# A change to a kernel

A Trainium2 kernel in Tile. Each change is traced through the code before it is run; then its result is given, and at the end why.

## The inputs

From the reference program:

~~~python
kernel_name = 'mk_conv_preact_d2_conv_nhwc64_970ad4'
~~~

The reference program's inputs, by name, type and shape:

~~~text
x: float32 [1, 512, 512, 64]
L0_conv_src_mask: int32 [1, 512]
L0_conv_norm_scale: float32 [64]
L0_conv_norm_bias: float32 [64]
L0_conv_Wl: float32 [64, 128]
L0_conv_bl: float32 [128]
L0_conv_Wr: float32 [64, 128]
L0_conv_br: float32 [128]
L0_conv_Wlg: float32 [64, 128]
L0_conv_blg: float32 [128]
L0_conv_Wrg: float32 [64, 128]
L0_conv_brg: float32 [128]
L0_conv_Wog: float32 [64, 128]
L0_conv_bog: float32 [128]
L0_conv_out_norm_scale: float32 [128]
L0_conv_out_norm_bias: float32 [128]
L0_conv_Wo: float32 [128, 64]
L0_conv_bo: float32 [64]
L1_conv_src_mask: int32 [1, 512]
L1_conv_norm_scale: float32 [64]
L1_conv_norm_bias: float32 [64]
L1_conv_Wl: float32 [64, 128]
L1_conv_bl: float32 [128]
L1_conv_Wr: float32 [64, 128]
L1_conv_br: float32 [128]
L1_conv_Wlg: float32 [64, 128]
L1_conv_blg: float32 [128]
L1_conv_Wrg: float32 [64, 128]
L1_conv_brg: float32 [128]
L1_conv_Wog: float32 [64, 128]
L1_conv_bog: float32 [128]
L1_conv_out_norm_scale: float32 [128]
L1_conv_out_norm_bias: float32 [128]
L1_conv_Wo: float32 [128, 64]
L1_conv_bo: float32 [64]
~~~

## The kernel

This version passes the check below. Parts that the changes do not touch are left out, as marked.

~~~python
from contextlib import ExitStack
import concourse.bass as bass
import concourse.tile as tile
from concourse import mybir
from concourse._compat import with_exitstack
from concourse.masks import make_identity
F32 = mybir.dt.float32
I32 = mybir.dt.int32
AF = mybir.ActivationFunctionType
ALU = mybir.AluOpType
AX = mybir.AxisListType
PSUM = bass.MemoryType.PSUM
DRAM = bass.MemoryType.DRAM
P = 128
WIN = 4
NEAR = 2 * WIN + 1
S = 64
JC = 128
JW = 32
JU = 8
JQ = 4
NU = JC // JU
HB = 8
HA = 32
# ... lines 25 to 27 left out
_NAMES = [
    "src_mask", "norm_scale", "norm_bias", "Wl", "bl", "Wr", "br", "Wlg", "blg", "Wrg", "brg",
    "Wog", "bog", "out_norm_scale", "out_norm_bias", "Wo", "bo",
]
def col(v: bass.AP) -> bass.AP:
    return v.rearrange("(p o) -> p o", o=1)
def row(v: bass.AP) -> bass.AP:
    return v.rearrange("(o n) -> o n", o=1)
def mid(v: bass.AP, n: int) -> bass.AP:
    p, c = v.shape
    return v.unsqueeze(1).broadcast_to([p, n, c])
def last(v: bass.AP, n: int) -> bass.AP:
    p, c = v.shape
    return v.unsqueeze(2).broadcast_to([p, c, n])
class Block:
    def __init__(self, s: int, lo: int, hi: int):
        self.s, self.lo, self.hi, self.m = s, lo, hi, hi - lo
def row_blocks(n: int) -> list:
    step = S - 2 * WIN
    starts = list(range(0, n - S, step)) + [n - S]
    blocks, done = [], 0
    for s in starts:
        hi = S if s + S == n else S - WIN
        blocks.append(Block(s, done - s, hi))
        done = s + hi
    return blocks
@with_exitstack
def tile_two_banded_layers(
    ctx: ExitStack,
    tc: tile.TileContext,
    x: bass.AP,
    layers: list,
    out: bass.AP,
):
    nc = tc.nc
    _, L, _, D = x.shape
    H = layers[0]["Wl"].shape[1]
    x, out = x[0], out[0]
    G = D // 2
    blocks = row_blocks(L)
    LH = L // 2
    const = ctx.enter_context(tc.tile_pool(name="const", bufs=1))
    sm = ctx.enter_context(tc.tile_pool(name="sm", bufs=2))
    dram = ctx.enter_context(tc.tile_pool(name="dram", bufs=1, space=DRAM))
    ps2 = ctx.enter_context(tc.tile_pool(name="ps2", bufs=2, space=PSUM))
    first = ctx.enter_context(ExitStack())
# ... lines 74 to 80 stand in the diff
    make_identity(nc, ident)
    all_ones = const.tile([P, P], F32, name="all_ones")
    nc.vector.memset(all_ones, 1.0)
    ones_row = const.tile([1, P], F32, name="ones_row")
    nc.vector.memset(ones_row, 1.0)
    same = const.tile([P, D], F32, name="same")
    nc.vector.tensor_tensor(same, ident[:, :D], ident[:, D:], ALU.add)
    pair = const.tile([P, G], F32, name="pair")
    nc.vector.tensor_reduce(pair, same.rearrange("p (g t) -> p g t", t=2), AX.X, ALU.add)
    nc.vector.tensor_scalar(
        same.rearrange("p (g t) -> p g t", t=2), last(pair, 2), 1.0 / (2.0 * L * L), None, ALU.mult
# ... lines 92 to 96 left out
    def rsqrt(o: bass.AP, v: bass.AP, vec=nc.vector, e=nc.vector):
        p, n = v.shape
        t, u = (
            sm.tile([P, 3 * NB], F32, tag=f"rsqrt{i}", name="rsqrt", bufs=1)[:p, :n]
            for i in range(2)
        )
        vec.tensor_scalar(
            o.bitcast(I32), v.bitcast(I32), -0.5, float(0x5F3759DF), ALU.mult, ALU.add
# ... lines 105 to 107 left out
        e.tensor_scalar(u, t, -10.0 / 3.0, None, ALU.add)
        e.tensor_tensor(t, t, u, ALU.mult)
        e.tensor_scalar(t, t, 5.0, None, ALU.add)
        e.tensor_tensor(o, o, t, ALU.mult)
        e.tensor_tensor(t, o, o, ALU.mult)
        e.tensor_tensor(t, t, v, ALU.mult)
        e.tensor_scalar(t, t, -27.0 / 1024.0, 0.5625, ALU.mult, ALU.add)
        e.tensor_tensor(o, o, t, ALU.mult)
    PARTS = (
        ("right", 2 * H), ("left", 2 * H), ("gate", H), ("Wo", D), ("ob", 1), ("add", 2 * D),
        ("m", LH), ("m2", LH), ("near", NEAR * JQ),
    )
    n_pack = sum(n for _, n in PARTS)
    def views(pack: bass.AP) -> dict:
        r, at = {}, 0
# ... lines 123 to 147 stand in the diff
            return f[nm]
        f = {}
        load = nc.scalar.dma_start
        new("raw", [P, 5 * H])
        new("ns", [P, 1])
        new("nb", [P, 1])
        for e in range(2):
            part = slice(e * D, (e + 1) * D)
            for n, nm in enumerate(("r", "rg", "l", "lg", "og")):
                load(f["raw"][part, n * H : (n + 1) * H], w[f"W{nm}"])
            load(f["ns"][part], col(w["norm_scale"]))
            load(f["nb"][part], col(w["norm_bias"]))
        new("brow", [1, 5 * H])
        for n, nm in enumerate(("r", "rg", "l", "lg", "og")):
            load(f["brow"][:, n * H : (n + 1) * H], row(w[f"b{nm}"]))
        load(new("osc", [H, 1]), col(w["out_norm_scale"]))
        load(new("obr", [H, 1]), col(w["out_norm_bias"]))
        load(new("wo", [H, D]), w["Wo"])
# ... lines 166 to 182 stand in the diff
        nc.vector.tensor_scalar(brow, brow, 1.0 / D, None, ALU.mult)
        hb = tmp.tile([P, P], F32, tag="hb", name=f"hb{i}")
        nc.vector.tensor_scalar(hb, half, f["nb"], None, ALU.mult)
        aug = tmp.tile([P, 5 * H], F32, tag="aug", name=f"aug{i}")
        nc.vector.tensor_scalar(aug, raw, f["ns"], None, ALU.mult)
        for nm, lo, hi in (("right", 0, 2), ("left", 2, 4), ("gate", 4, 5)):
            lo, hi = lo * H, hi * H
            pm = one_bank()[:, : hi - lo]
            nc.tensor.matmul(pm, lhsT=half, rhs=aug[:, lo:hi], start=True, stop=True)
            pb = one_bank()[:, : hi - lo]
            nc.tensor.matmul(pb, lhsT=hb, rhs=raw[:, lo:hi], start=True, stop=False)
            nc.tensor.matmul(pb, lhsT=ones_row, rhs=brow[:, lo:hi], start=False, stop=True)
            nc.vector.tensor_tensor(r[nm], aug[:, lo:hi], pm, ALU.subtract)
            nc.vector.tensor_tensor(r[nm], r[nm], pb, ALU.add)
        osc = f["osc"]
        tiny = tmp.tile([H, 1], F32, tag="tiny", name=f"tiny{i}")
        nc.vector.tensor_tensor(tiny, osc, osc, ALU.mult)
        nc.vector.tensor_scalar(tiny, tiny, 1e-37, None, ALU.is_lt)
        keep_os = tmp.tile([H, 1], F32, tag="keep_os", name=f"keep_os{i}")
        nc.vector.tensor_scalar(keep_os, tiny, -1.0, 1.0, ALU.mult, ALU.add)
        nc.vector.tensor_tensor(osc, osc, keep_os, ALU.mult)
        nc.vector.tensor_scalar(tiny, tiny, 1e-18, None, ALU.mult)
        nc.vector.tensor_tensor(osc, osc, tiny, ALU.add)
        inv = tmp.tile([H, 1], F32, tag="inv", name=f"inv{i}")
        nc.vector.reciprocal(inv, osc)
        nc.vector.tensor_tensor(r["ob"], f["obr"], inv, ALU.mult)
        nc.vector.tensor_scalar(r["Wo"], f["wo"], osc, None, ALU.mult)
        pb = one_bank()
# ... lines 211 to 226 stand in the diff
        nc.tensor.matmul(pm[:, :L], lhsT=ones_row, rhs=mf, start=True, stop=True)
        for e in range(2):
            part = slice(e * S, (e + 1) * S)
            for o in range(2):
                nc.vector.tensor_copy(
                    r["m"][part].rearrange("p (n o k) -> p o n k", o=2, k=2)[:, o],
                    pm[part, e * LH : (e + 1) * LH].rearrange(
                        "p (n k o) -> p o n k", o=2, k=2
# ... lines 235 to 246 stand in the diff
    gb = const.tile([P, D], F32, name="gb")
    shift = const.tile([P, D], F32, name="shift")
    total = const.tile([P, G], F32, name="total")
    def group_affine(mean: bass.AP, var: bass.AP, pool):
        ve = pool.tile([P, D], F32, name="g_ve")
        nc.vector.tensor_scalar(ve, var, GN_EPS, None, ALU.add)
        rsqrt(ga, ve)
        nc.vector.scalar_tensor_tensor(gb, mean, -1.0, ga, ALU.mult, ALU.mult)
    def input_stats():
        flat = x.rearrange("h w c -> (h w) c").rearrange("(p n) c -> p n c", p=P)
        per = L * L // P
        nt = min(128, per)
        n_t = per // nt
        with tc.tile_pool(name="gnx", bufs=3) as gx, tc.tile_pool(name="gns", bufs=1) as gs:
            st = gs.tile([P, G, n_t, 6], F32, name="gn_st")
            for t in range(n_t):
                xt = gx.tile([P, nt, D], F32, name="gn_x")
                nc.sync.dma_start(xt, flat[:, t * nt : (t + 1) * nt, :])
                for g in range(G):
                    nc.vector.bn_stats(st[:, g, t, :], xt[:, :, 2 * g : 2 * g + 2])
            mv = gs.tile([P, G, 2], F32, name="gn_mv")
            for g in range(G):
                nc.vector.bn_aggr(mv[:, g, :], st[:, g, :, :].rearrange("p t s -> p (t s)"))
            pm = one_bank()
            mean = gs.tile([P, G], F32, name="gn_mean")
            nc.vector.tensor_copy(mean, mv[:, :, 0])
            nc.tensor.matmul(pm[:, :G], lhsT=all_ones, rhs=mean, start=True, stop=True)
            tot = total
            nc.vector.tensor_scalar(tot, pm[:, :G], 1.0 / P, None, ALU.mult)
            dev = gs.tile([P, G], F32, name="gn_dev")
            nc.vector.tensor_tensor(dev, mean, tot, ALU.subtract)
            nc.vector.tensor_tensor(dev, dev, dev, ALU.mult)
            nc.vector.tensor_tensor(dev, dev, mv[:, :, 1], ALU.add)
            pv = one_bank()
            nc.tensor.matmul(pv[:, :G], lhsT=all_ones, rhs=dev, start=True, stop=True)
            var = gs.tile([P, G], F32, name="gn_var")
            nc.vector.tensor_scalar(var, pv[:, :G], 1.0 / P, None, ALU.mult)
            mc = gs.tile([P, D], F32, name="gn_mc")
            vc = gs.tile([P, D], F32, name="gn_vc")
            spread(mc, tot)
            spread(vc, var)
            group_affine(mc, vc, gs)
# ... lines 289 to 310 stand in the diff
        def __getattr__(self, name: str):
            f = getattr(self.engine, name)
            return lambda *a, **k: tc.keep_in_program_order(f(*a, **k))
    class en:
# ... lines 315 to 336 stand in the diff
        if u.near is None:
            rows = slice(u.blk.s, u.blk.s + S)
# ... lines 339 to 357 stand in the diff
        z = u.z.rearrange("p (k t) c -> p k t c", t=2)
        m = u.mean.unsqueeze(3).broadcast_to([P, JU // 2, 2, D])
        en.gpsimd.tensor_tensor(z, z, m, ALU.subtract)
        en.gpsimd.tensor_tensor(u.z, u.z, last(u.rs, D), ALU.mult)
    def transposed(u: Unit):
        u.t = ztp.tile([P, JU // 2, P], F32, tag="zT", name="zT")
        pt = one_bank()
        for k in range(JU // 2):
            en.tensor.transpose(
                pt[:, k * P : (k + 1) * P],
                u.z[:, 2 * k : 2 * k + 2, :].rearrange("p j c -> p (j c)"), ident,
            )
        en.scalar.activation(u.t.rearrange("c k p -> c (k p)"), pt, AF.Identity, bias=1.0)
        if u.near is None:
            en.sync.dma_start(later[u.at], u.t)
    def place(k: int, e: int) -> int:
        return k // 2 * 4 + 2 * e + k % 2
    def projected(u: Unit, q: int, w: bass.AP):
        pr = two_banks().rearrange("p (e k h) -> p e k h", e=2, k=JQ // 2)
        for k in range(JQ // 2):
            for e in range(2):
                part = slice(e * D, (e + 1) * D)
                en.tensor.matmul(
                    pr[:, e, k, :], lhsT=u.t[part, q // 2 + k, :], rhs=w[part],
                    start=True, stop=True,
                )
        return pr
    def right(u: Unit, q: int, w: dict):
        pr = projected(u, q, w["right"]).rearrange("p e k h -> p (e k) h")
# ... lines 387 to 427 stand in the diff
        j0 = c % 2 * (JC - JW)
        R = RO[:, :, j0 : j0 + JC, :]
        pb = two_banks()
        ph = pb.rearrange("i (h j) -> i h j", j=JC)
        for turn in range(2):
            for h in range(HB // 2):
                for e in range(2):
                    part = slice(e * S, (e + 1) * S)
                    hh = (turn ^ e) * (HB // 2) + h
                    en.tensor.matmul(
                        ph[part, hh, :], lhsT=A[part, :, h0 % HA + hh],
                        rhs=R[part, (h0 + hh) // 2, :, hh % 2],
                        start=True, stop=True,
                    )
        q = HB // 4
        for n in range(2):
            o = R[:, h0 // 2 + n * q : h0 // 2 + (n + 1) * q]
            v = pb.rearrange("i (h t j) -> i h j t", t=2, j=JC)[:, n * q : (n + 1) * q]
            if on_scalar[n]:
                en.scalar.copy(o, v)
            else:
# ... lines 449 to 458 stand in the diff
        v = sm.tile([P, 3 * NB], F32, tag="var", name="var", bufs=1)[:, : ni + no]
        r = sm.tile([P, 3 * NB], F32, tag="rs", name="rs", bufs=3)[:, : ni + no]
        if ni:
            en.vector.tensor_scalar(
                v[:, :ni].rearrange("p (k t) -> p k t", t=2), sti[:, : ni // 2, 2::3],
                1.0 / D, LN_EPS, ALU.mult, ALU.add,
            )
            for n, u in enumerate(ins):
                u.rs = r[:, n * JU : (n + 1) * JU]
        if no:
            js = slice(outs[0].j, outs[0].j + no)
            vo = v[:, ni:]
            en.vector.scalar_tensor_tensor(
                vo.rearrange("p (k t) -> p k t", t=2), sto[:, :, 2::3], 1.0 / H,
                w["m2"][:, js].rearrange("p (k t) -> p k t", t=2), ALU.mult, ALU.mult,
            )
            en.vector.tensor_scalar(vo, vo, LN_EPS, None, ALU.add)
            nm = sm.tile([P, NB], F32, tag="nm", name="nm")[:, :no]
            en.vector.tensor_scalar(
                nm.rearrange("p (k t) -> p k t", t=2), sto[:, :, 1::3], -1.0, None, ALU.mult
            )
        rsqrt(r, v, en.vector, en.gpsimd)
        if no:
            ro = r[:, ni:]
            en.gpsimd.tensor_tensor(ro, ro, w["m"][:, js], ALU.mult)
            en.gpsimd.tensor_tensor(nm, nm, ro, ALU.mult)
            for n, o in enumerate(outs):
                o.rs, o.nm = ro[:, n * JU : (n + 1) * JU], nm[:, n * JU : (n + 1) * JU]
    def norm(o: Out):
# ... lines 488 to 494 stand in the diff
        o.t = ztg.tile([P, JU // 2, P], F32, tag="zg", name="zg")
        en.sync.dma_start(o.t, later[o.at])
    def gates(o: Out, w: dict):
        b = o.blk
        o.g = []
        pgs = [
            one_bank()[:, : 2 * JQ * b.m].rearrange("h (k p) -> h k p", p=b.m) for e in range(2)
        ]
        for e, pg in enumerate(pgs):
            part = slice(e * D, (e + 1) * D)
            en.tensor.matmul(
                pg, lhsT=w["gate"][part],
                rhs=o.t[part].rearrange("c k (e p) -> c (k e) p", e=2)[:, :, b.lo : b.hi],
                start=True, stop=True,
            )
        for pg in pgs:
            g = gp.tile([H, 2 * JQ * (S - WIN)], F32, tag="gate", name="gate")
            g = g[:, : 2 * JQ * b.m].rearrange("h (k p) -> h k p", p=b.m)
            en.scalar.activation(g, pg, AF.Sigmoid)
            o.g.append(g)
    def turned(o: Out, w: dict):
        b = o.blk
        o.zh = []
        for e in range(2):
            pt = one_bank()
            for k in range(JQ):
                en.tensor.transpose(
                    pt[:, k * P : (k + 1) * P], o.on[:, place(k, e), :], ident
                )
            zh = wk.tile([H, 2 * JQ * (S - WIN)], F32, tag="zh", name="zh")
            zh = zh[:, : 2 * JQ * b.m].rearrange("h (k p) -> h k p", p=b.m)
            en.vector.scalar_tensor_tensor(
                zh, pt.rearrange("h (k p) -> h k p", p=S)[:, :, b.lo : b.hi], w["ob"], o.g[e],
                ALU.add, ALU.mult,
            )
            o.zh.append(zh)
    def rows_of(v: bass.AP, o: Out, e: int):
        b, j = o.blk, e * LH + o.j
        return v[b.s + b.lo : b.s + b.hi, j : j + JU, :].rearrange("p (k t) c -> p k (t c)", t=2)
    def fetch(src: bass.AP, o: Out, w: dict, n: int):
        o.xr = XR[n % len(XR)]
        m = o.blk.m
        for e in range(2):
            en.sync.dma_start(o.xr[e * m : (e + 1) * m, :, : 2 * D], rows_of(src, o, e))
    def biased(o: Out, w: dict):
        m = o.blk.m
        f = o.xr[: 2 * m, :, : 2 * D]
        en.gpsimd.tensor_tensor(f, f, mid(w["add"][: 2 * m], JU // 2), ALU.add)
    def end(dst: bass.AP, o: Out, w: dict):
        m = o.blk.m
        po = one_bank()[: 2 * m, :].rearrange("i (j c) -> i j c", c=D)
        for k in range(JQ):
# ... lines 547 to 550 left out
                    rhs=w["Wo"], start=True, stop=True,
                )
        f = o.xr[: 2 * m, :, : 2 * D]
        en.vector.tensor_tensor(
            f, po.rearrange("i (k t) c -> i k (t c)", t=2), f, ALU.add
        )
        for e in range(2):
            en.sync.dma_start(rows_of(dst, o, e), o.xr[e * m : (e + 1) * m, :, : 2 * D])
    def sums(o: Out, first: bool, final: bool):
        m = o.blk.m
        for k in range(JU // 2):
            en.tensor.matmul(
# ... lines 563 to 569 stand in the diff
        own = NU - JW // JU
        units, outs, lefts, mixes, looks, slabs = {}, {}, {}, {}, {}, {}
        for c in range(n_chunks):
            b, t0 = blocks[c // per], (c + 1) * NU
            for k in range(NU):
# ... lines 575 to 581 stand in the diff
            for n in range(H // HB):
# ... lines 583 to 590 stand in the diff
        loads, affines, inners = {}, {}, {}
        count = [1, 1, 1, 2, 1, 1, 1, 2, 1, 0, 1, 1, 1, 0, 1, 1]
        ahead = {}
        done = -5 - NU
        for t in range(-7 - NU, n_chunks * NU):
            for _ in range(count[t % NU]):
                ahead[done + 7] = t
                done += 1
        for t in range(n_chunks * NU):
            for u in inputs(t):
# ... lines 601 to 610 stand in the diff
                fetch(src, outs[t + 1], w, t + 1)
            for c, h in slabs.get(t, []):
                A[c, h] = take_left(c // per, h)
            for o in looks.get(t, []):
                if sto is None:
                    sto = sm.tile([P, NB // 2, 6], F32, tag="sto", name="sto"), []
                st, os = sto
                for k in range(JU // 2):
# ... lines 619 to 625 stand in the diff
            for at, u in inners.get(t, []):
                key = at // 4
                if key not in sti:
                    sti[key] = sm.tile([P, 3 * NB // 4, 6], F32, tag="sti", name="sti", bufs=3), []
                st, us = sti[key]
                n = len(us) * (JU // 2)
                u.mean = st[:, n : n + JU // 2, 1::3]
                todo += [(u, st[:, n : n + JU // 2, :], k) for k in range(JU // 2)]
                us.append(u)
            for v in todo[: len(todo) // 2]:
                inner_stats(*v)
            if t in units:
# ... lines 638 to 645 stand in the diff
                transposed(u)
            if t in outs:
                turned(outs[t], w)
                biased(outs[t], w)
            for v in todo[len(todo) // 2 :]:
                inner_stats(*v)
            if t - 1 in outs:
                end(dst, outs[t - 1], w)
            if stats and t - 2 in outs:
                sums(outs[t - 2], t - 2 == first_t, t - 2 == last_t)
            if t % 4 == 1:
                st, us = sti.pop((t + 3) // 4, (None, []))
                so, os = sto or (None, [])
                sto = None
                if us or os:
                    solve(w, us, os, st, so)
            if t + 1 in outs:
                norm(outs[t + 1])
            for n, (c, h0) in enumerate(mixes.get(t, [])):
                mix(c, A[c, h0 // HA], h0, [True, n == 0])
    def mid_stats(sm):
        sums = sm.tile([P, 2], F32, tag="t_sums", name="t_sums")
        sq = sm.tile([P, P], F32, tag="t_sq", name="t_sq")
        nc.vector.tensor_copy(sums[:, 0:1], acc[:, 2 * D :])
        nc.vector.tensor_tensor(sq, acc[:, : 2 * D], ident, ALU.mult)
        nc.vector.tensor_reduce(sums[:, 1:2], sq, AX.X, ALU.add)
        rhs = sm.tile([P, 2, D], F32, tag="t_rhs", name="t_rhs")
        for i in range(2):
            nc.vector.tensor_scalar(rhs[:, i, :], same, sums[:, i : i + 1], None, ALU.mult)
        pm = one_bank()[:, : 2 * D]
        nc.tensor.matmul(
            pm, lhsT=all_ones, rhs=rhs.rearrange("p i c -> p (i c)"), start=True, stop=True
        )
        ev = sm.tile([P, 2 * D], F32, tag="t_ev", name="t_ev")
        nc.vector.tensor_copy(ev, pm)
        var = sm.tile([P, D], F32, tag="t_var", name="t_var")
        nc.vector.tensor_tensor(var, ev[:, :D], ev[:, :D], ALU.mult)
# ... lines 683 to 695 stand in the diff
    nc = _bacc.Bacc("TRN2", target_bir_lowering=False, num_devices=1)
    aps = {}
    for name in _INS:
        a = arrays[f"in_{name}_dram"]
        aps[name] = nc.dram_tensor(
            f"in_{name}_dram", a.shape, mybir.dt.from_np(a.dtype), kind="ExternalInput"
        ).ap()
    out = nc.dram_tensor("out_0_dram", aps["x"].shape, F32, kind="ExternalOutput").ap()
    layers = [{n: aps[f"L{i}_conv_{n}"] for n in _NAMES} for i in range(2)]
    with tile.TileContext(nc) as tc:
        tile_two_banded_layers(tc, aps["x"], layers, out)
# ... lines 707 to 714 left out
~~~

## The check

Each version is built for the chip and then run in the instruction-level simulator with its race detector on. The run must end, and the outputs must be finite and agree with the reference within bounds. A version can fail by a data race, a semaphore race, a deadlock, NaN or inf, wrong values, a read of memory that it has not written, or a refusal by the build. The simulator fills memory that was never written with NaN and refuses most reads of bytes that still belong to an earlier tile. Tile gives a tile its slot at its first write; tiles of one tag take their slots in the order in which the code first writes them, while other ready work may be reordered; a deadlock over slots is found when the kernel is built.

## Change 1, to the kernel above

~~~diff
--- before.py
+++ after.py
@@ -74,7 +74,7 @@
     ps = first.enter_context(tc.tile_pool(name="ps", bufs=3, space=PSUM))
     psa = first.enter_context(tc.tile_pool(name="psa", bufs=1, space=PSUM))
     mid_x = dram.tile([L, L, D], F32, name="mid_x")
-    slab = S * (S + 2) * HA
+    slab = S * (S + 2 * WIN) * HA
     size = H // HA * slab
     left_of = dram.tile([len(blocks), size], F32, name="left_of")
     ident = const.tile([P, P], F32, name="ident")
@@ -123,25 +123,16 @@
         for nm, n in PARTS:
             r[nm] = pack[:, at : at + n]
             at += n
-        r["near"] = r["near"].rearrange("p (d r) -> p d r", r=JQ)
         return r
-    def rectangles(i0: int, i1: int):
-        while i0 < i1:
-            q, r = divmod(i0, JQ)
-            if r or i1 - i0 < JQ:
-                n = min(JQ - r, i1 - i0)
-                yield q, q + 1, r, r + n
-                i0 += n
-            else:
-                n = (i1 - i0) // JQ
-                yield q, q + n, 0, JQ
-                i0 += n * JQ
-    def near_rows(d: int):
-        return max(0, -d), L - max(0, d)
-    def strided(v: bass.AP, at: int, q: int, r: int, step: int, n: int) -> bass.AP:
-        return bass.AP(
-            tensor=v.tensor, offset=v.offset + at, ap=[[JQ * step, q], [step, r], [1, n]]
-        )
+    def runs(n0: int, n1: int):
+        n = n0
+        while n < n1:
+            r, k = divmod(n, NEAR)
+            m = min(NEAR - k, n1 - n)
+            yield n - n0, r, k, m
+            n += m
+    def strided(v: bass.AP, at: int, *dims) -> bass.AP:
+        return bass.AP(tensor=v.tensor, offset=v.offset + at, ap=[list(d) for d in dims])
     def fetch_layer(i: int, w: dict, tmp) -> dict:
         def new(nm: str, shape: list, dt=F32):
             f[nm] = tmp.tile(shape, dt, name=f"{nm}_{i}")
@@ -166,17 +157,12 @@
         load(new("bo", [1, D]), row(w["bo"]))
         load(new("mi", [1, L], I32), w["src_mask"])
         load(new("mq", [P, JQ], I32), w["src_mask"][0].rearrange("(q r) -> q r", r=JQ))
-        nc.gpsimd.memset(new("ci", [P, NEAR, JQ], I32), 0)
-        for k in range(NEAR):
-            d = k - WIN
-            for q0, q1, r0, r1 in rectangles(*near_rows(d)):
-                at = JQ * q0 + r0 + d
-                load(
-                    f["ci"][q0:q1, k, r0:r1],
-                    strided(w["src_mask"], at, q1 - q0, r1 - r0, 1, 1).rearrange(
-                        "q r o -> q (r o)"
-                    ),
-                )
+        nc.gpsimd.memset(new("ci", [P, JQ, NEAR], I32), 0)
+        load(f["ci"][1 : P - 1], strided(w["src_mask"], JQ - WIN, (JQ, P - 2), (1, JQ), (1, NEAR)))
+        m = w["src_mask"]
+        for r in range(JQ):
+            load(f["ci"][:1, r, WIN - r :], m[:, : NEAR - WIN + r])
+            load(f["ci"][P - 1 :, r, : NEAR - 1 - r], m[:, L - NEAR + 1 + r :])
         return f
     def solve_layer(i: int, f: dict, r: dict, tmp, half: bass.AP):
         raw, brow = f["raw"], f["brow"]
@@ -211,16 +197,6 @@
         nc.tensor.matmul(pb[:, :D], lhsT=ones_row, rhs=f["bo"], start=True, stop=True)
         add = r["add"].rearrange("p (t c) -> p t c", c=D)
         nc.vector.tensor_copy(add[:, 0, :], pb[:, :D])
-        if i == 0:
-            bias = tmp.tile([P, G], F32, name="bias")
-            nc.vector.tensor_reduce(
-                bias, add[:, 0, :].rearrange("p (g t) -> p g t", t=2), AX.X, ALU.add
-            )
-            nc.vector.scalar_tensor_tensor(bias, bias, 0.5, total, ALU.mult, ALU.add)
-            spread(shift, bias)
-        op = ALU.add if i else ALU.subtract
-        nc.vector.tensor_tensor(add[:, 0, :], add[:, 0, :], shift, op)
-        nc.vector.tensor_copy(add[:, 1, :], add[:, 0, :])
         mf = tmp.tile([1, L], F32, tag="mf", name=f"mf{i}")
         nc.vector.tensor_copy(mf, f["mi"])
         pm = one_bank()
@@ -235,12 +211,24 @@
                     )[:, o],
                 )
         nc.vector.tensor_tensor(r["m2"], r["m"], r["m"], ALU.mult)
-        near = r["near"]
-        nc.vector.tensor_copy(near, f["ci"])
-        nc.vector.tensor_tensor(near, near, near, ALU.mult)
+        nc.vector.tensor_copy(r["near"].rearrange("p (r k) -> p r k", k=NEAR), f["ci"])
         mq = tmp.tile([P, JQ], F32, tag="mqf", name=f"mqf{i}")
         nc.vector.tensor_copy(mq, f["mq"])
-        nc.vector.tensor_tensor(near, near, mid(mq, NEAR), ALU.mult)
+        nc.vector.tensor_tensor(mq, mq, mq, ALU.mult)
+        near = r["near"].rearrange("p (r k) -> p r k", k=NEAR)
+        nc.vector.tensor_tensor(near, near, last(mq, NEAR), ALU.mult)
+    def shifted(i: int, r: dict, tmp):
+        add = r["add"].rearrange("p (t c) -> p t c", c=D)
+        if i == 0:
+            bias = tmp.tile([P, G], F32, name="bias")
+            nc.vector.tensor_reduce(
+                bias, add[:, 0, :].rearrange("p (g t) -> p g t", t=2), AX.X, ALU.add
+            )
+            nc.vector.scalar_tensor_tensor(bias, bias, 0.5, total, ALU.mult, ALU.add)
+            spread(shift, bias)
+        op = ALU.add if i else ALU.subtract
+        nc.vector.tensor_tensor(add[:, 0, :], add[:, 0, :], shift, op)
+        nc.vector.tensor_copy(add[:, 1, :], add[:, 0, :])
     def spread(o: bass.AP, v: bass.AP):
         nc.vector.tensor_copy(o.rearrange("p (g t) -> p g t", t=2), last(v, 2))
     ga = const.tile([P, D], F32, name="ga")
@@ -289,22 +277,6 @@
     pack = const.tile([P, n_pack], F32, name="pack")
     spare = dram.tile([P, n_pack], F32, name="spare")
     w = views(pack)
-    with tc.tile_pool(name="setup", bufs=1) as tmp:
-        half = tmp.tile([P, P], F32, name="half")
-        nc.vector.memset(half, 0.0)
-        for e in range(2):
-            nc.vector.memset(half[e * D : (e + 1) * D, e * D : (e + 1) * D], 1.0 / D)
-        nothing = tmp.tile([P, S * (S + 2) // 2], F32, name="nothing")
-        nc.gpsimd.memset(nothing, 0.0)
-        got = [fetch_layer(i, v, tmp) for i, v in enumerate(layers)]
-        input_stats()
-        z = left_of.rearrange("b (p n) -> (b p) n", n=S * (S + 2) // 2)
-        for n in range(0, z.shape[0], P):
-            nc.sync.dma_start(z[n : n + P], nothing[: min(P, z.shape[0] - n)])
-        solve_layer(0, got[0], w, tmp, half)
-        later_pack = tmp.tile([P, n_pack], F32, name="later_pack")
-        solve_layer(1, got[1], views(later_pack), tmp, half)
-        nc.sync.dma_start(spare, later_pack)
     class InOrder:
         def __init__(self, engine):
             self.engine = engine
@@ -315,22 +287,9 @@
         tensor, vector, scalar, gpsimd, sync = map(
             InOrder, (nc.tensor, nc.vector, nc.scalar, nc.gpsimd, nc.sync)
         )
-    keep = ctx.enter_context(tc.tile_pool(name="keep", bufs=1))
-    RO = keep.tile([P, H // 2, 2 * JC - JW, 2], F32, name="RO")
-    XR = [keep.tile([P, JU // 2, 2 * D + 1], F32, name=f"XR{i}") for i in range(4)]
-    for t in XR:
-        nc.vector.memset(t, 1.0)
-    acc = psa.tile([P, 512], F32, name="acc")[:, : 2 * D + 1]
-    later = dram.tile([len(blocks) * LH // JU, P, JU // 2, P], F32, name="later")
     zp = ctx.enter_context(tc.tile_pool(name="zp", bufs=12))
-    ztp = ctx.enter_context(tc.tile_pool(name="ztp", bufs=3))
-    ztg = ctx.enter_context(tc.tile_pool(name="ztg", bufs=2))
-    lp = ctx.enter_context(tc.tile_pool(name="lp", bufs=2))
-    wk = ctx.enter_context(tc.tile_pool(name="wk", bufs=3))
-    onp = ctx.enter_context(tc.tile_pool(name="onp", bufs=1))
-    gp = ctx.enter_context(tc.tile_pool(name="gp", bufs=3))
     class Unit:
-        def __init__(self, at: int, blk: Block = None, j: int = 0, near: tuple = None):
+        def __init__(self, at: int, blk: Block = None, j: int = 0, near: int = None):
             self.at, self.blk, self.j, self.near = at, blk, j, near
     def load(src: bass.AP, u: Unit):
         u.z = zp.tile([P, JU, D], F32, tag="z", name="z")
@@ -339,19 +298,36 @@
             for e, j in enumerate((u.j, LH + u.j)):
                 en.sync.dma_start(u.z[e * S : (e + 1) * S], src[rows, j : j + JU, :])
             return
-        for n, k in enumerate(u.near):
-            z, d = u.z[:, n * JQ : (n + 1) * JQ, :], k - WIN
-            i0, i1 = near_rows(d)
-            for q0, q1, r0, r1 in rectangles(i0, i1):
-                at = ((JQ * q0 + r0) * (L + 1) + d * L) * D
+        spans = [(0, u.near, u.near + JU)]
+        if u.near + JU > NEAR * JQ:
+            spans = [(o, u.near, u.near + JQ) for o in range(0, JU, JQ)]
+        for o0, n0, n1 in spans:
+            for o, r, k, m in runs(n0, n1):
+                z = u.z[:, o0 + o : o0 + o + m, :].rearrange("q m c -> q (m c)")
+                at, q0, q1 = r * (L + 1) + k - WIN, 0, P
+                pieces = []
+                if r == 0 and k < WIN:
+                    q0, g = 1, min(m, WIN - k)
+                    pieces = [(0, 0, g, 0), (0, g, m, at + g)]
+                if r == JQ - 1 and k + m > WIN + 1:
+                    q1, g = P - 1, max(0, WIN + 1 - k)
+                    end = (P - 1) * JQ * (L + 1) + at
+                    pieces = [(P - 1, 0, g, end), (P - 1, g, m, L * L - m)]
                 en.sync.dma_start(
-                    z[q0:q1, r0:r1, :], strided(src, at, q1 - q0, r1 - r0, (L + 1) * D, D)
+                    z[q0:q1],
+                    strided(
+                        src, (q0 * JQ * (L + 1) + at) * D, (JQ * (L + 1) * D, q1 - q0), (1, m * D)
+                    ),
                 )
-            for q0, q1, r0, r1 in (*rectangles(0, i0), *rectangles(i1, L)):
-                en.sync.dma_start(z[q0:q1, r0:r1, :], src[0:1, : r1 - r0, :])
-    def affine(u: Unit):
-        en.gpsimd.tensor_tensor(u.z, u.z, mid(ga, JU), ALU.mult)
-        en.gpsimd.tensor_tensor(u.z, u.z, mid(gb, JU), ALU.add)
+                for q, g0, g1, a in pieces:
+                    if g0 < g1:
+                        en.sync.dma_start(
+                            z[q : q + 1, g0 * D : g1 * D],
+                            strided(src, a * D, (D, 1), (1, (g1 - g0) * D)),
+                        )
+    def affine(u: Unit, engine):
+        engine.tensor_tensor(u.z, u.z, mid(ga, JU), ALU.mult)
+        engine.tensor_tensor(u.z, u.z, mid(gb, JU), ALU.add)
     def inner_stats(u: Unit, st: bass.AP, k: int):
         en.vector.bn_stats(st[:, k, :], u.z[:, 2 * k : 2 * k + 2, :].rearrange("p t c -> p c t"))
     def inner_norm(u: Unit):
@@ -387,41 +363,45 @@
         sg = wk.tile([P, JQ, H], F32, tag="sg", name="sg")
         en.scalar.activation(sg, pr[:, :, H:], AF.Sigmoid)
         en.vector.tensor_tensor(
-            u.R[:, :, q : q + JQ, :],
+            RO[:, :, u.c + q : u.c + q + JQ, :],
             pr[:, :, :H].rearrange("p j (h t) -> p h j t", t=2),
             sg.rearrange("p j (h t) -> p h j t", t=2), ALU.mult,
         )
-    def left(u: Unit, n: int, w: dict):
-        k, q = u.near[n], n * JQ
+    def left(u: Unit, q: int, w: dict):
+        n0 = u.near + q
         pr = projected(u, q, w["left"])
         sg = wk.tile([P, JQ, H], F32, tag="sg", name="sg")
-        sv = sg.rearrange("p (k e) h -> p e k h", e=2)
-        en.scalar.activation(sv, pr[:, :, :, H:], AF.Sigmoid)
-        en.gpsimd.tensor_tensor(sg, sg, last(w["near"][:, k, :], H), ALU.mult)
-        en.vector.tensor_tensor(sv, pr[:, :, :, :H], sv, ALU.mult)
-        d = k - WIN
-        i0, i1 = near_rows(d)
-        for n, b in enumerate(blocks):
-            for q0, q1, r0, r1 in rectangles(max(i0, b.s + b.lo), min(i1, b.s + b.hi)):
-                i = JQ * q0 + r0 - b.s
-                at = n * size + ((i + d) * S + i) * HA
+        sl = sg.rearrange("p j h -> p (j h)").rearrange("p (s j x) -> p s j x", j=JQ, x=HA)
+        sv = sl.rearrange("p s (k e) x -> p e k s x", e=2)
+        for e in range(2):
+            en.scalar.activation(
+                sv[:, e], pr[:, e, :, H:].rearrange("p k (s x) -> p k s x", x=HA), AF.Sigmoid
+            )
+        near = w["near"][:, n0 : n0 + JQ].unsqueeze(1).unsqueeze(3)
+        en.gpsimd.tensor_tensor(sl, sl, near.broadcast_to([P, H // HA, JQ, HA]), ALU.mult)
+        for e in range(2):
+            en.vector.tensor_tensor(
+                sv[:, e], pr[:, e, :, :H].rearrange("p k (s x) -> p k s x", x=HA), sv[:, e],
+                ALU.mult,
+            )
+        for o, r, k, m in runs(n0, n0 + JQ):
+            for n, b in enumerate(blocks):
+                q0 = b.s // JQ
+                at = n * size + (r * (S + 2 * WIN + 1) + k) * HA
                 en.sync.dma_start(
-                    bass.AP(
-                        tensor=left_of.tensor, offset=left_of.offset + at,
-                        ap=[
-                            [JQ * (S + 1) * HA, q1 - q0], [(S + 1) * HA, r1 - r0],
-                            [slab, H // HA], [1, HA],
-                        ],
+                    strided(
+                        left_of, at, (JQ * (S + 2 * WIN + 1) * HA, S // JQ), (slab, H // HA),
+                        (1, m * HA),
                     ),
-                    sg[q0:q1, r0:r1, :].rearrange("q r (h x) -> q r h x", x=HA),
+                    sl[q0 : q0 + S // JQ, :, o : o + m, :].rearrange("q s j x -> q s (j x)"),
                 )
     def take_left(n: int, h: int) -> bass.AP:
         A = lp.tile([P, S, HA], F32, tag="A", name="A")
-        at = h * slab
+        at = n * size + h * slab + WIN * HA
         for e in range(2):
             en.sync.dma_start(
                 A[e * S : (e + 1) * S].rearrange("p i h -> p (i h)"),
-                left_of[n, at : at + S * S * HA].rearrange("(p x) -> p x", p=S),
+                strided(left_of, at, ((S + 2 * WIN) * HA, S), (1, S * HA)),
             )
         return A
     def mix(c: int, A: bass.AP, h0: int, on_scalar: list):
@@ -449,10 +429,11 @@
                 en.vector.tensor_copy(o, v)
     class Out:
         def __init__(self, blk: Block, u: Unit):
-            self.blk, self.at, self.j, self.RO = blk, u.at, u.j, u.R
+            self.blk, self.at, self.j, self.c = blk, u.at, u.j, u.c
     def out_stats(o: Out, st: bass.AP, k: int):
         en.vector.bn_stats(
-            st[:, k, :], o.RO[:, :, 2 * k : 2 * k + 2, :].rearrange("p h j t -> p h t j")
+            st[:, k, :],
+            RO[:, :, o.c + 2 * k : o.c + 2 * k + 2, :].rearrange("p h j t -> p h t j"),
         )
     def solve(w: dict, ins: list, outs: list, sti, sto):
         ni, no = len(ins) * JU, len(outs) * JU
@@ -488,7 +469,7 @@
         o.on = onp.tile([P, JU, H], F32, tag="on", name="on")
         for j in range(JU):
             en.scalar.activation(
-                o.on[:, j, :].rearrange("p (h t) -> p h t", t=2), o.RO[:, :, j, :],
+                o.on[:, j, :].rearrange("p (h t) -> p h t", t=2), RO[:, :, o.c + j, :],
                 AF.Identity, bias=o.nm[:, j : j + 1], scale=o.rs[:, j : j + 1],
             )
     def recall(o: Out):
@@ -563,7 +544,7 @@
                 acc, lhsT=o.xr[: 2 * m, k, : 2 * D], rhs=o.xr[: 2 * m, k, :],
                 start=first and k == 0, stop=final and k == JU // 2 - 1,
             )
-    def layer(src: bass.AP, dst: bass.AP, w: dict, stats: bool):
+    def layer(src: bass.AP, dst: bass.AP, w: dict, stats: bool, then=None):
         per = LH // JC
         n_chunks = len(blocks) * per
         LAG = NU + 12
@@ -575,7 +556,7 @@
                 t = c * NU + k
                 units[t] = u = Unit(t, blk=b, j=c % per * JC + k * JU)
                 j = k * JU if c % 2 == 0 else (JC + k * JU if k < own else JC - JW + (k - own) * JU)
-                u.R = RO[:, :, j : j + JU, :]
+                u.c = j
             for f in range(NU):
                 o = outs[c * NU + LAG + f] = Out(b, units[c * NU + (f + own) % NU])
                 looks.setdefault(t0 + (6 + f if f > 3 else 8 + f // 2), []).append(o)
@@ -583,8 +564,9 @@
                 mixes.setdefault(t0 + n // 2, []).append((c, n * HB))
             for h in range(H // HA):
                 slabs.setdefault(max(NU - 2, t0 + 2 * h - (2 if h > 1 else 10)), []).append((c, h))
-        for n in range(0, NEAR, 2):
-            lefts[n + 3] = Unit(n + 3, near=(n, min(n + 1, NEAR - 1)))
+        for n in range(0, NEAR * JQ, JU):
+            t = 3 + n // JU * 2
+            lefts[t] = Unit(t, near=n)
         first_t, last_t = min(outs), max(outs)
         def inputs(t: int) -> list:
             return [d[t] for d in (units, lefts) if t in d]
@@ -601,10 +583,17 @@
                 loads.setdefault(ahead[t] - 2, []).append(u)
                 affines.setdefault(ahead[t], []).append(u)
                 inners.setdefault(ahead[t] + 1, []).append((t, u))
+        early = [u for t in sorted(loads) for u in loads[t] if u.near is None and u.at < 7]
+        for u in early:
+            load(src, u)
+        yield
         A, sti, sto = {}, {}, None
         for t in range(min(loads), last_t + 3):
+            if then and t == max(units) + 2:
+                then()
             for u in loads.get(t, []):
-                load(src, u)
+                if u not in early:
+                    load(src, u)
             if t + 2 in outs:
                 recall(outs[t + 2])
             if t + 1 in outs:
@@ -619,7 +608,7 @@
                     out_stats(o, st[:, len(os) * (JU // 2) :], k)
                 os.append(o)
             for u in affines.get(t, []):
-                affine(u)
+                affine(u, en.vector if u.at < NU + 4 else en.gpsimd)
             if t in outs:
                 gates(outs[t], w)
             todo = []
@@ -638,8 +627,8 @@
                 for q in range(0, JU, JQ):
                     right(units[t], q, w)
             if t in lefts:
-                for n in range(len(set(lefts[t].near))):
-                    left(lefts[t], n, w)
+                for q in range(0, min(JU, NEAR * JQ - lefts[t].near), JQ):
+                    left(lefts[t], q, w)
             for u in inputs(t + 2):
                 inner_norm(u)
             for u in inputs(t + 1):
@@ -683,13 +672,47 @@
         nc.vector.tensor_tensor(var, ev[:, D:], var, ALU.subtract)
         nc.vector.tensor_scalar(var, var, 0.0, None, ALU.max)
         group_affine(ev[:, :D], var, sm)
-    layer(x, mid_x, w, True)
+    two = layer(mid_x, out, w, False)
+    one = layer(x, mid_x, w, True, lambda: next(two))
+    with tc.tile_pool(name="setup", bufs=1) as tmp:
+        half = tmp.tile([P, P], F32, name="half")
+        nc.vector.memset(half, 0.0)
+        for e in range(2):
+            nc.vector.memset(half[e * D : (e + 1) * D, e * D : (e + 1) * D], 1.0 / D)
+        nothing = tmp.tile([P, S * (S + 2 * WIN) // 2], F32, name="nothing")
+        nc.gpsimd.memset(nothing, 0.0)
+        got = [fetch_layer(i, v, tmp) for i, v in enumerate(layers)]
+        later_pack = tmp.tile([P, n_pack], F32, name="later_pack")
+        for i, (f, r) in enumerate(zip(got, (w, views(later_pack)))):
+            solve_layer(i, f, r, tmp, half)
+        input_stats()
+        next(one)
+        z = left_of.rearrange("b (p n) -> (b p) n", n=S * (S + 2 * WIN) // 2)
+        for n in range(0, z.shape[0], P):
+            nc.scalar.dma_start(z[n : n + P], nothing[: min(P, z.shape[0] - n)])
+        for i, r in enumerate((w, views(later_pack))):
+            shifted(i, r, tmp)
+        nc.scalar.dma_start(spare, later_pack)
+    keep = ctx.enter_context(tc.tile_pool(name="keep", bufs=1))
+    RO = keep.tile([P, H // 2, 2 * JC - JW, 2], F32, name="RO")
+    XR = [keep.tile([P, JU // 2, 2 * D + 1], F32, name=f"XR{i}") for i in range(4)]
+    for t in XR:
+        nc.vector.memset(t, 1.0)
+    acc = psa.tile([P, 512], F32, name="acc")[:, : 2 * D + 1]
+    later = dram.tile([len(blocks) * LH // JU, P, JU // 2, P], F32, name="later")
+    ztp = ctx.enter_context(tc.tile_pool(name="ztp", bufs=3))
+    ztg = ctx.enter_context(tc.tile_pool(name="ztg", bufs=2))
+    lp = ctx.enter_context(tc.tile_pool(name="lp", bufs=2))
+    wk = ctx.enter_context(tc.tile_pool(name="wk", bufs=3))
+    onp = ctx.enter_context(tc.tile_pool(name="onp", bufs=1))
+    gp = ctx.enter_context(tc.tile_pool(name="gp", bufs=3))
+    next(one, None)
     nc.sync.dma_start(pack, spare)
     with tc.tile_pool(name="ms", bufs=1) as ms:
         mid_stats(ms)
     first.close()
     ps = ctx.enter_context(tc.tile_pool(name="ps_all", bufs=4, space=PSUM))
-    layer(mid_x, out, w, False)
+    next(two, None)
 _INS = ["x"] + [f"L{i}_conv_{n}" for i in range(2) for n in _NAMES]
 def build(arrays):
     import concourse.bacc as _bacc
~~~

### Trace

1. Inventory, in diff order.
- `slab` goes from S*(S+2)*HA to S*(S+8)*HA, which resizes DRAM `left_of`.
- `near` becomes flat. `rectangles`/`near_rows` give way to `runs`, and `strided` takes free dims.
- `ci` is now [P, JQ, NEAR] with new mask DMAs.
- The shift part of `solve_layer` moves to `shifted`. The mask squares move from `near` to `mq`.
- The setup block moves to the end. Pools `keep`, `ztp`, `lp` and others open after it, while `zp` opens before it.
- `load` gets new near spans and edge pieces. `affine` takes an engine.
- `left` and `take_left` use a new layout. `u.R` becomes `u.c`.
- `layer` becomes a generator with early loads and a `then` hook.

2. Sizes. `two_banks()` viewed as (e k h) with h = 2H, and `same` built from `ident[:, :D]` and `ident[:, D:]`, give D = 64 and H = 128. L = P*JQ = 512. Blocks start at 0, 56, ..., 392, 448: nine, each start a multiple of 4.

3. Is A transposed? The old load took x[i+d, i] and stored it at (i+d)*S + i, so A[p, c] came from x[p, c]. The new load starts at `r * (L + 1) + k - WIN` plus q*4*513, which is x[i, i+k-4]. It is stored at i*73 + k = i*72 + (j+4), with j = i+k-4. `take_left` starts at WIN*HA with row stride 72*HA, so again A[p, c] comes from x[p, c]. The contraction keeps its meaning.

4. Bounds of `left_of`. With local i = 63 and k = 8 the slot is 63*73+8 = 4607, and a slab has 4608. Columns -4..-1 and 64..67 fall in the padding, with no wrap into a neighbour row. `take_left` ends at 63*72+4+64 = 4604. Zero fill: 2304 elements per row, 256 rows per block, 2304 rows, 18 DMAs of 128; all is covered. Output rows outside lo..hi now hold finite partial sums, but `rows_of` and the `b.lo : b.hi` slices drop them. For c in 4..59 all nine p lie in 0..63.

5. Masks. `ci[q,r,k]` should be mask[4q+r+k-4]. For q = 1 the offset is 0; for q = 126 the end is 500+3+8 = 511. Partition 0, r = 3: k = 1..8 from mask 0..7, both 8 wide. Partition 127, r = 0: k = 0..7 from 504..511; r = 3: 5 elements from 507. The rest is the memset zero. Does the square sit on the right factor? Old: ci squared (row i+d) times mq (column i). New: the row is i, carried by mq squared, and the column carries ci once. Equal.

6. Near loads.
- near = 0: run (0, 0, 0, 8), at = -4, q0 = 1. The main DMA covers 127 partitions from 2052-4. Partition 0 gets four filler elements, then x[0, 0..3] at items 4..7.
- near = 8: run r=0,k=8,m=1, then r=1,k=0,m=7 at 509, which is non-negative; the wrong neighbours are masked by zero and finite.
- near = 24: r=2,k=6,m=3; r=3,k=0,m=5 ends for q=127 at 260604+1535+5 = 262144, exactly L*L.
- near = 32: two spans of four, r=3,k=5. q1 = 127, g = 0, and the piece reads L*L-4 onward, so both halves of z are written. `left` then takes q = 0 only.

Every byte of each z tile is filled.

7. Operands in `left`. `sl` is (s j x) = 4*4*32, and `sv[:, e]` has free dims 2, 4, 32, as does the PSUM side. The mask broadcast is [P,4,4,32]. GpSimd touches only SBUF; VectorE has one PSUM input. Each `runs` piece stores (q, s, m*32) on both sides. `near` is read flat, as `views` now leaves it.

8. Names before first use. `next(one)` in setup runs the schedule and `load`, which needs `zp`, `en`, `blocks` and `src`, all defined above. `RO`, `XR`, `acc`, `later` and `lp` are first touched after `next(one, None)`. The local `end` in `load` shadows the function only there. `shifted` reads `total`, written in `input_stats`, and `add[:, 0, :]`, written in `solve_layer`; i = 0 fills `shift` before i = 1 reads it.

9. Does the z rotation deadlock? It has 12 slots. Load steps from `count`: unit 7 at -2, 8 at -1, 9 at 0, 10 and 11 at 1, 12 at 2. Lefts 3, 5, 7, 9, 11 load beside their units. Early units 0..6 go first, but cumulative counts after that match the old ones. The 17th load (left 11, t = 1) needs five releases: units 0, 1, 2, 3 and left 3, done at t = 2. Their zT tiles (3 slots) need T0 and T1 free, whose `later` stores precede that load on sync. The 18th needs transposed(4) at t = 3, whose zT slot needs T2 stored at t = 1, ahead of the 18th load. This closes provided any released slot serves. Under strict rotation the 17th would wait for unit 4 and T2's store would sit behind it. Slots come from a free pool, so that cycle is not formed.

10. Affine on VectorE for `u.at < NU + 4`: left 11 has affine at t = 3, its load freed at t = 2. Units 15 and 16 have affine at t = 7, their loads freed by transposed(7) at t = 6. Always earlier in program order.

11. Early loads of layer two. n_chunks = 18, max(units) = 287, so the hook fires at t = 289, before the loop end at 317. They read mid_x rows 0..63, columns 0..55 and 256..311. Blocks 0 and 1 finish storing by about t = 92, so the writes precede the reads in the trace. z tiles of layer one were all transposed by t = 286. The units hold raw data; `affine` comes after `mid_stats` sets ga and gb. No PSUM is held across `first.close()`.

12. Space during setup: tmp about 36.6 KB, gn_x 98304, gns about 13.7 KB, z 24576, const about 8.4 KB, sm several KB. This is near 190 KB against about 208 KiB. The later phase keeps its old tiles.

13. DRAM order between the zero fill on the scalar queue, band stores on sync and the `take_left` reads rests on Tile tracking hand-built APs by their tensor. `strided` keeps `v.tensor`, so the edges are drawn.

14. Weighing: no certain fault appears. The riskiest new access is the early read of mid_x inside layer one, closed by `t == max(units) + 2` lying far after block 1's stores. The next is the reordered z allocation, closed by the free pool. The forecast is a pass, with a residual deadlock risk at step 9.

Verdict before the run: it passes the check (chance of passing: 80 in 100).

### Result

The version passed the check. It also gave the right result on a Trainium2 chip.

## Why change 1 passed

A near version deadlocked:

~~~text
DeadlockException: Deadlock detected!
Tile z_1172 (needed by I-1173, InstDMACopy from kernel.py::299) is waiting for a slot of tag 'z' (without tag= or offset=, a tile's tag is its name) of pool 'zp' (bufs=12); all of that tag's slots are held by z_1030, z_1050, z_1088, z_1091, z_1102, z_1125, z_1128, z_1169, z_949, z_952, z_955, z_958.
If the tiles on a line above must be live at the same time, raise bufs= for their tag or give some of them another tag.
  line 727, in kernel: nc = build(arrays)
  line 720, in build: with tile.TileContext(nc) as tc:
~~~

From that version to this one (the hunks that bear on the fault; 10 others are left out):

~~~diff
--- before.py
+++ after.py
@@ -313,14 +299,31 @@
                 en.sync.dma_start(u.z[e * S : (e + 1) * S], src[rows, j : j + JU, :])
             return
-        for n, k in enumerate(u.near):
-            z, d = u.z[:, n * JQ : (n + 1) * JQ, :], k - WIN
-            i0, i1 = near_rows(d)
-            for q0, q1, r0, r1 in rectangles(i0, i1):
-                at = ((JQ * q0 + r0) * (L + 1) + d * L) * D
-                en.scalar.dma_start(
-                    z[q0:q1, r0:r1, :], strided(src, at, q1 - q0, r1 - r0, (L + 1) * D, D)
+        spans = [(0, u.near, u.near + JU)]
+        if u.near + JU > NEAR * JQ:
+            spans = [(o, u.near, u.near + JQ) for o in range(0, JU, JQ)]
+        for o0, n0, n1 in spans:
+            for o, r, k, m in runs(n0, n1):
+                z = u.z[:, o0 + o : o0 + o + m, :].rearrange("q m c -> q (m c)")
+                at, q0, q1 = r * (L + 1) + k - WIN, 0, P
+                pieces = []
+                if r == 0 and k < WIN:
+                    q0, g = 1, min(m, WIN - k)
+                    pieces = [(0, 0, g, 0), (0, g, m, at + g)]
+                if r == JQ - 1 and k + m > WIN + 1:
+                    q1, g = P - 1, max(0, WIN + 1 - k)
+                    end = (P - 1) * JQ * (L + 1) + at
+                    pieces = [(P - 1, 0, g, end), (P - 1, g, m, L * L - m)]
+                en.sync.dma_start(
+                    z[q0:q1],
+                    strided(
+                        src, (q0 * JQ * (L + 1) + at) * D, (JQ * (L + 1) * D, q1 - q0), (1, m * D)
+                    ),
                 )
-            for q0, q1, r0, r1 in (*rectangles(0, i0), *rectangles(i1, L)):
-                en.scalar.dma_start(z[q0:q1, r0:r1, :], src[0:1, : r1 - r0, :])
+                for q, g0, g1, a in pieces:
+                    if g0 < g1:
+                        en.sync.dma_start(
+                            z[q : q + 1, g0 * D : g1 * D],
+                            strided(src, a * D, (D, 1), (1, (g1 - g0) * D)),
+                        )
     def affine(u: Unit, engine):
         engine.tensor_tensor(u.z, u.z, mid(ga, JU), ALU.mult)
~~~

The tight place is the z rotation at t = 1, where units 10 and 11 and left 11 load. `en.sync.dma_start(` for the main piece and for the edge pieces keeps it right.

In the near version those near loads were `en.scalar.dma_start(`. The message fits this count. Names three apart fit plain loads, so z_949 to z_958 are likely units 3 to 6. The other eight holders are left 3, left 5, unit 7, left 7, units 8 and 9, left 9 and unit 10. z_1172 is likely unit 11, the 16th tile, which needs unit 3's slot.

Left 11 follows unit 11 in tag order, so its scalar load waits too. `InOrder` puts that load ahead of ScalarE's evacuation in `transposed(2)`. At t = 2 TensorE must run `right` for unit 2, which reads that `u.t`, before it transposes unit 3 and frees its z. That closes the cycle.

On sync, left 11's load merely queues behind unit 11's. ScalarE and TensorE go on and free unit 3, then left 3. The T0 and T1 stores already stand ahead on sync. The rules come from the code and the check's statement on slots; the message lists the holders but not this chain.

The trace in hindsight. The forecast was right, and step 9 decided it. Step 8 misplaces one thing: `XR` is already filled by `nc.vector.memset(t, 1.0)` before `next(one, None)`, and the layer code uses it and the other names inside that call, not after it. What holds is that all of them are defined before the call. Step 9's counts stand: left 11 is the 17th load, five releases are units 0 to 3 and left 3, and T0 and T1 are stored before it. It is thin, though: it never says that `right` for unit 2 needs ScalarE before unit 3 can be transposed. "Slots come from a free pool" was builder behaviour taken on a page's word, and step 13's "rests on Tile tracking hand-built APs" was a guess. The pass settles the doubts over deadlock, space and values for this version; the near version's cycle was found in the build, so it has no chip run.

To carry over. When a load that may wait for a tile slot sits on an in-order compute engine's queue, check whether later work of that engine is needed to free the slot. Count the tag's tiles, and for each load beyond `bufs` follow the chain through every engine.
